# A change to a kernel

A Trainium2 kernel in Tile for eight cores. Each change is traced through the code before it is run; then its result is given, and at the end why.

## The inputs

From the reference program:

~~~python
kernel_name = 'mk_flamingo_gated_d2_seqx_r8_33f818'
~~~

The reference program's inputs, by name, type and shape, before any split over the cores:

~~~text
x: bfloat16 [64, 64, 128]
ctx_1024: bfloat16 [64, 64, 128]
g_xattn: bfloat16 [2]
g_ffn: bfloat16 [2]
L0_xattn_Wg: bfloat16 [128, 8]
L0_xattn_bg: bfloat16 [8]
L0_xattn_W1: bfloat16 [8, 128, 512]
L0_xattn_b1: bfloat16 [8, 512]
L0_xattn_W2: bfloat16 [8, 512, 128]
L0_xattn_b2: bfloat16 [8, 128]
L0_ffn_gate_w: bfloat16 [32, 128]
L0_ffn_gate_bias: bfloat16 [32]
L0_ffn_w_gate: bfloat16 [32, 64, 128]
L0_ffn_w_up: bfloat16 [32, 64, 128]
L0_ffn_w_down: bfloat16 [32, 128, 64]
L0_ffn_sh_gate: bfloat16 [128, 128]
L0_ffn_sh_up: bfloat16 [128, 128]
L0_ffn_sh_down: bfloat16 [128, 128]
L1_xattn_W_Q: bfloat16 [128, 128]
L1_xattn_b_Q: bfloat16 [128]
L1_xattn_W_K: bfloat16 [128, 128]
L1_xattn_b_K: bfloat16 [128]
L1_xattn_W_V: bfloat16 [128, 128]
L1_xattn_b_V: bfloat16 [128]
L1_xattn_W_O: bfloat16 [128, 128]
L1_xattn_b_O: bfloat16 [128]
L1_ffn_W1: bfloat16 [512, 128]
L1_ffn_b1: bfloat16 [512]
L1_ffn_W2: bfloat16 [128, 512]
L1_ffn_b2: bfloat16 [128]
~~~

## The kernel

This version passes the check below. Parts that the changes do not touch are left out, as marked.

~~~python
import contextlib
import concourse.bass as bass
import concourse.tile as tile
from concourse import mybir
from concourse.kernels.custom_comms.mesh import tile_mesh_allgather_device
BF = mybir.dt.bfloat16
HF = mybir.dt.float16
F32 = mybir.dt.float32
ALU = mybir.AluOpType
ACT = mybir.ActivationFunctionType
AX = mybir.AxisListType
GROUPS = [list(range(8))]
BIG = 3.0e38
NH = 2
TH = 2
HT = 256
LEAD = 3000.0
TICK, PHASE = 3413.0, 1850.0
PLA, PLB = "CCCCCCCC", "CCCCCCCC"
LEADG = 3000.0
LEAD3 = 0.0
LEAD4 = 0.0
NM = 4
NB = 4
class Bank:
    def __init__(self, vid, shadow, steps=()):
        self.vid, self.shadow, self.steps = vid, shadow, steps
    def _step(self, method, *args, **kw):
        return Bank(self.vid, getattr(self.shadow, method)(*args, **kw), self.steps + ((method, args, kw),))
    def __getitem__(self, key):
        return self._step("__getitem__", key)
    def __getattr__(self, name):
        if name in ("rearrange", "bitcast", "unsqueeze", "broadcast_to"):
            return lambda *args, **kw: self._step(name, *args, **kw)
        return getattr(self.shadow, name)
    def real(self, bank):
        for method, args, kw in self.steps:
            bank = getattr(bank, method)(*args, **kw)
        return bank
class Engine:
    def __init__(self, sched, name, eng):
        self.sched, self.name = sched, name
    def __getattr__(self, method):
        def call(*args, **kw):
            self.sched.add([(self.name, method)], args, kw)
        return call
class Schedule:
    LAT = {"PE": 200, "DVE": 130, "ACT": 140, "POOL": 90, "SP": 60}
    SELF = {"PE": 0, "DVE": 127, "ACT": 110, "POOL": 101, "SP": 0}
    TABLE = {"Silu": "silu", "Exp": "exp", "Gelu": "gelu"}
    def __init__(self, engines):
        self.engines = engines
        self.ops, self.hist, self.nv, self.kind, self.lead, self.parts = [], {}, 0, {}, 0.0, None
    def bank(self, shadow, kind):
        self.nv += 1
        self.kind[self.nv] = kind
        return Bank(self.nv, shadow)
# ... lines 58 to 61 left out
        row = 1
# ... lines 63 to 103 left out
    @contextlib.contextmanager
    def fuse(self):
        self.parts = []
        yield
        parts, self.parts = self.parts, None
        self.record(parts)
    def add(self, alts, args, kw):
        alts = [(x[0], x[1], x[2] if len(x) > 2 else kw) for x in alts]
        if self.parts is not None:
            self.parts.append((alts, args))
        else:
            self.record([(alts, args)])
    def record(self, parts):
# ... lines 117 to 119 left out
        for alts, args in parts:
# ... lines 121 to 148 left out
            else:
                for e, m, k in alts:
                    x = op["alts"].setdefault(e, [0, []])
                    x[0] = max(x[0], self.cost(e, m, k, w + r))
                    x[1].append((m, args, k))
            if eng == "PE":
                op["weight"] += kw["out"].free_size() * kw["lhsT" if "lhsT" in kw else "in_"].partition_size() / 128
            acc = method == "matmul" and not kw["start"]
            for ap, wr in [(a, False) for a in r] + [(a, True) for a in w]:
                b = self.box(ap)
                if method == "matmul" and wr and kw["start"]:
                    b = (b[0] // 32 * 32, -(-b[1] // 32) * 32, 0, 1 << 20)
                vid = getattr(ap, "vid", None)
                if vid:
                    op["vids"].add(vid)
                me.append((vid or ap.tensor.name, b, wr, acc and wr))
        pe = op["eng"] == "PE"
        for name, b, wr, ac in me:
            for j, b2, wr2, ac2 in self.hist.get(name, []):
                bank = name in self.kind and (self.ops[j]["eng"] == "PE") != pe
                if (wr or wr2) and not (ac and ac2) and b[0] < b2[1] and b2[0] < b[1] and (bank or (b[2] < b2[3] and b2[2] < b[3])):
                    op["pred"][j] = True
        for name, b, wr, ac in me:
            self.hist.setdefault(name, []).append((i, b, wr, ac))
        self.ops.append(op)
    def lat(self, a, ea, eb):
        if a["dma"]:
            return 900
        return self.SELF[ea] if ea == eb else self.LAT[ea]
    def run(self, banks, pools):
# ... lines 179 to 181 left out
        for op in ops:
            for j in op["pred"]:
                succ[j].append(op["i"])
            for v in op["vids"]:
                uses[v] = uses.get(v, 0) + 1
# ... lines 187 to 197 left out
        for op in ops:
            if not left[op["i"]]:
                for e in op["alts"]:
                    avail[e].append(op["i"])
        dma_free = hw_free = 0.0
        table = None
        order = []
        held, idle, place = {}, {b: 0.0 for b in range(len(banks))}, {}
        count = {}
        lane, nd = [0.0] * 8, 0
        def claim(i):
            need = [v for v in ops[i]["vids"] if v not in place]
            if not need:
                return 0.0, []
            allowed, keep = pools[self.kind[need[0]]]
            can = sorted((idle[b], b) for b in allowed if b in idle)
            if len(can) < len(need) + keep:
                return None
            return can[len(need) - 1][0], list(zip(need, [b for _, b in can]))
        while len(order) < len(ops):
            best = None
            for e, lst in avail.items():
                cand, short = [], []
                for i in lst:
                    cl = claim(i)
                    if cl is None:
                        short.append(i)
                        continue
                    t = max(free[e], ready[i], cl[0])
                    if ops[i]["table"] and ops[i]["table"] != table:
                        t += 1283
                    alts = ops[i]["alts"]
                    if len(alts) > 1:
                        mine = t + alts[e][0]
                        if any(max(free[x] + sum(ops[j]["alts"][x][0] for j in avail[x] if prio[j] > prio[i] and ready[j] <= t and (x == "DVE" or len(ops[j]["alts"]) == 1)),
                                   ready[i]) + alts[x][0] < mine for x in alts if x != e):
                            continue
                    cand.append((t, i, cl[1]))
                if short:
                    top = max(short, key=lambda i: prio[i])
# ... lines 238 to 245 left out
            op = ops[i]
            if op["table"]:
                table = op["table"]
            for x in op["alts"]:
                avail[x].remove(i)
# ... lines 251 to 258 left out
            free[e] = end = t + dur
            if op["dma"] and e == "POOL":
                free[e] = t + 510
                end = max(dma_free, t + 1500) + op["dma"] + 3000
# ... lines 263 to 274 left out
            for v in op["vids"]:
                uses[v] -= 1
                held[v] = max(held.get(v, 0.0), end + self.LAT[e])
                if not uses[v]:
                    idle[place[v]] = held[v]
            order.append(i)
            for k in succ[i]:
                left[k] -= 1
                if not left[k]:
                    for x in ops[k]["alts"]:
                        avail[x].append(k)
                    ready[k] = max((ops[j]["end"] + 0 for j in ops[k]["pred"] if "end" in ops[j]), default=0.0)
                ready[k] = max(ready[k], end + self.lat(op, e, ops[k]["eng"]))
            op["end"] = end
        real = lambda a: a.real(banks[place[a.vid]][:]) if isinstance(a, Bank) else a
# ... lines 290 to 294 left out
def input_shard_spec():
    ax = ("core_a", "core_b", "hbm")
    return {"x": (ax, None, None), "ctx_1024": (ax, None, None)}
def kernel(tc, ins, outs):
# ... lines 299 to 301 left out
    with contextlib.ExitStack() as st:
        cst = st.enter_context(tc.sbuf_pool(name="cst", bufs=1))
        pp = st.enter_context(tc.psum_pool(name="pp", bufs=1))
        banks = [pp.tile([128, 512], F32, name="ps%d" % i, tag="ps%d" % i) for i in range(8)]
        turn = {}
        sch = Schedule({"DVE": nc.vector, "ACT": nc.scalar, "POOL": nc.gpsimd, "PE": nc.tensor, "SP": nc.sync})
        V, S, G, PE, SP = [Engine(sch, n, e) for n, e in sch.engines.items()]
        def bank(kind, dt=F32):
            b = sch.bank(banks[0][:], kind)
            return b if dt == F32 else b.bitcast(dt)
        big = bigt = lambda dt=F32: bank("big", dt)
        sm = lambda dt=F32: bank("sm", dt)
        ya = lambda: bank("ya")
        def yacc():
            return ya()[:, 0:HT].rearrange("p (t d) -> p t d", d=128)
        def c(shape, dt, name):
            return cst.tile(shape, dt, name=name, tag=name)
        works = {}
        def w(shape, dt, name, bufs=2):
            k = turn.get(name, 0)
            turn[name] = k + 1
            key = "%s_%d" % (name, k % bufs)
            if key not in works:
                works[key] = c(shape, dt, key)
            return works[key]
        man = contextlib.ExitStack()
        man.enter_context(tc.manual_schedule(engines=None))
# ... lines 329 to 335 left out
        brow = c([1, 4, 128], BF, "brow")
        SP.dma_start(out=brow[0:1, 0, 0:8], in_=ins["L0_xattn_bg"].unsqueeze(0))
        w1 = c([128, 8, 512], BF, "w1")
        w1p = c([128, 8, 512], HF, "w1p")
        for g in range(4):
            SP.dma_start(out=w1[:, 2 * g:2 * g + 2, :], in_=ins["L0_xattn_W1"][2 * g:2 * g + 2].rearrange("e d f -> d e f"))
        G.dma_start(out=w1p[127:128, :, :], in_=ins["L0_xattn_b1"].unsqueeze(0))
        kx = c([128, NH * NB, 2, 2, 64], HF, "kx")
        vb = c([128, 64, 2, 9], HF, "vb")
        selc = c([128, 2, 2], F32, "selc")
        msc = c([128, 4], F32, "msc")
# ... lines 347 to 349 left out
        bqe = c([1, 2, 4, 2, 16], BF, "bqe")
        nmx = [c([128, 2, 4, 32], HF, "nmx%d" % h) for h in range(NH)]
        onesl = c([1, 512], BF, "onesl")
        onesrow = c([1, 128], BF, "onesrow")
        def make_identity_(t):
            V.memset(t[:], 0.0)
            G.affine_select(out=t[:], in_=t[:], compare_op=ALU.not_equal, fill=1.0, base=0, pattern=[[-1, 128]], channel_multiplier=1)
        dummy = c([128, 2], F32, "dummy")
        V.memset(dummy[:], 0.0)
        warm = c([128, 512], HF, "warm")
        V.memset(warm[:].bitcast(F32), 0.0)
        V.memset(onesrow[:], 1.0)
        V.memset(onesl[:], 1.0)
        V.memset(bke[:], 0.0)
        V.memset(bqe[:], 0.0)
        S.activation(out=dummy[:, 1:2], in_=dummy[:, 0:1], func=ACT.Silu)
        ident = c([128, 128], BF, "ident")
        make_identity_(ident)
        tm = c([128, 128], BF, "tm")
        G.affine_select(out=tm[:], in_=ident[:], compare_op=ALU.not_equal, fill=-1.0, base=-127, pattern=[[0, 128]], channel_multiplier=1)
        identh = c([128, 128], HF, "identh")
        make_identity_(identh)
        mhalf = c([128, TH], F32, "mhalf")
        V.memset(mhalf[:], -0.5)
# ... lines 374 to 397 left out
        for wT, n in ((wgT, "w_gate"), (wuT, "w_up")):
            flip(wT[:, 0:2048].unsqueeze(1), ins["L0_ffn_" + n].rearrange("e i d -> (e i) d"))
        for wT, m in ((wgT, "sh_gate"), (wuT, "sh_up")):
            flip(wT[:, 2048:2176].unsqueeze(1), ins["L0_ffn_" + m])
        flip(wdT[:, 16:17, :], ins["L0_ffn_sh_down"])
        f1r = c([128, 512], BF, "f1r")
        flip(f1r[:].unsqueeze(1), ins["L1_ffn_W1"])
        f2r = c([128, 512], BF, "f2r")
        flip(f2r[:].rearrange("p (c e) -> p c e", c=4), ins["L1_ffn_W2"])
        def wd_prep():
            for k in range(4):
                G.tensor_copy(out=wdc[:, 4 * k:4 * k + 4, :], in_=wdn[:].rearrange("p (q c) -> p c q", c=16)[:, 4 * k:4 * k + 4, :])
            flip(wdT[:, 0:16, :], wdc[:].rearrange("p c q -> p (c q)"))
        wd_prep()
        def small_loads():
            G.dma_start(out=g_s[:, 0:2], in_=ins["g_xattn"].partition_broadcast(128))
            G.dma_start(out=gw_s[0:32, :], in_=ins["L0_ffn_gate_w"])
            G.dma_start(out=g_s[:, 2:4], in_=ins["g_ffn"].partition_broadcast(128))
            G.dma_start(out=gb_s[:], in_=ins["L0_ffn_gate_bias"].partition_broadcast(128))
            G.dma_start(out=gw_s[32:36, :], in_=ins["L1_ffn_b1"].rearrange("(c p) -> c p", p=128))
            for be, n in ((bke, "b_K"), (bqe, "b_Q")):
                for e in range(2):
                    G.dma_start(out=be[0:1, e, :, 0, :], in_=ins["L1_xattn_" + n].rearrange("(g e c) -> e g c", g=4, e=2)[e].unsqueeze(0))
            for i, n in ((3, "xattn_b_V"), (1, "xattn_b_O"), (2, "ffn_b2")):
                G.dma_start(out=brow[0:1, i, :], in_=ins["L1_" + n].unsqueeze(0))
        small_loads()
        ev_dve = lambda o, i: V.tensor_copy(out=o, in_=i)
        ev_act = lambda o, i: S.copy(out=o, in_=i)
        ev_any = lambda o, i: sch.add([("DVE", "tensor_copy"), ("ACT", "copy")], (), dict(out=o, in_=i))
        ev_q = lambda o, i, b: sch.add([("DVE", "tensor_scalar", dict(out=o, in0=i, scalar1=b, scalar2=None, op0=ALU.add)),
                                        ("ACT", "activation", dict(out=o, in_=i, func=ACT.Identity, bias=b))], (), None)
        ev_k = lambda o, i, m, b: sch.add([("ACT", "activation", dict(out=o, in_=i, func=ACT.Identity, scale=m, bias=b)),
                                           ("DVE", "tensor_scalar", dict(out=o, in0=i, scalar1=m, scalar2=b, op0=ALU.mult, op1=ALU.add))], (), None)
        mult = lambda **kw: sch.add([("DVE", "tensor_tensor"), ("POOL", "tensor_tensor")], (), dict(op=ALU.mult, **kw))
        NT = NH * TH
        wps = ya()
        def keep_warm(n):
            for _ in range(n):
                PE.matmul(out=wps[:], lhsT=warm[:, 0:128], rhs=warm[:], start=True, stop=True)
# ... lines 437 to 440 left out
        lnk = [0]
        def ln_stats(src, pieces=False):
            stt = stp[lnk[0] % 4]
            lnk[0] += 1
            mv = w([128, TH, 2], F32, "bnmv", 3)
            rs = w([128, TH], F32, "bnrs", 3)
            for t in range(TH):
                V.bn_stats(out=stt[:, t, 0:6], in_=src[:, t, :])
            for t in range(TH):
                V.bn_aggr(out=mv[:, t, :], in_=stt[:, t, :])
            G.tensor_tensor(out=rs[:], in0=mv[:, :, 1], in1=mhalf[:], op=ALU.pow)
            return mv, rs
        def ln_norm(src, st_, one=False):
            mv, rs = st_
            xh = w([128, TH, 128], HF, "xh")
            for t in range(TH):
                V.tensor_scalar(out=xh[:, t, :], in0=src[:, t, :], scalar1=mv[:, t, 0:1], scalar2=rs[:, t:t + 1],
                                                                                    op0=ALU.subtract, op1=ALU.mult)
            if one:
                V.memset(xh[:, :, 127:128], 1.0)
            return xh
        def tpose(srcs, get=None):
            dt = srcs[0].dtype
            idt = ident if dt == BF else identh
            p = (get or sm)(dt)
            pv = p[:].rearrange("p (n m) -> p n m", m=128)
            k, m = srcs[0].shape
            for i, s_ in enumerate(srcs):
                PE.transpose(out=pv[0:m, i, 0:k], in_=s_, identity=idt[0:k, 0:k])
            return pv[0:m, 0:len(srcs), 0:k]
        def ln_T(xh, get=None):
            return tpose([xh[:, t, :] for t in range(TH)], get)
        def ln_ev(ps, nm, ev):
            xT = w([128, TH, 128], HF, "xT" + nm)
            ev(xT[:], ps)
            return xT[:].rearrange("p t m -> p (t m)")
# ... lines 477 to 480 left out
        for t in range(NT):
            PE.matmul(out=lgv[:, t, :], lhsT=ctxT[:, 0, HT * (t // TH) + t % TH:HT * (t // TH + 1):2], rhs=wg_s[:], start=True, stop=False)
            PE.matmul(out=lgv[:, t, :], lhsT=onesrow[:], rhs=brow[0:1, 0, 0:8], start=False, stop=True)
        xh1 = [None, None]
        xh1[0] = ln_norm(x_s[:, 0, :, :], st1[0], True)
        def fold(e):
            p = big()
            PE.matmul(out=p[:], lhsT=tm[:], rhs=w1[:, e, :], start=True, stop=True)
            ev_any(w1p[0:127, e, :], p[0:127, :])
        lg = c([128, NT, 8], F32, "lg")
        V.tensor_copy(out=lg[:], in_=lgv)
# ... lines 492 to 494 left out
        V.tensor_copy(out=m8b[:, :, 0:2], in_=m8[:, :, 0:2])
        sm2 = c([128, NT], F32, "sm2")
        V.tensor_tensor(out=sm2[:], in0=m8[:, :, 0], in1=m8[:, :, 1], op=ALU.add)
        ex = c([128, NT, 8], F32, "ex")
        V.scalar_tensor_tensor(out=ex[:], in0=sm2[:].unsqueeze(2).broadcast_to([128, NT, 8]), scalar=-0.5, in1=lg[:], op0=ALU.mult, op1=ALU.add)
        S.activation(out=ex[:], in_=ex[:], func=ACT.Tanh)
        lgr = c([128, NT, 8], F32, "lgr")
        for t in range(NT):
            V.match_replace(out=lgr[:, t, :], in_to_replace=m8b[:, t, :], in_values=lg[:, t, :], imm_value=-BIG)
        msk = c([128, NT, 8], F32, "msk")
        V.tensor_tensor(out=msk[:], in0=lg[:], in1=lgr[:], op=ALU.not_equal)
        V.scalar_tensor_tensor(out=msk[:], in0=ex[:], scalar=1.0, in1=msk[:], op0=ALU.add, op1=ALU.mult)
        xT1 = [None, None]
        p = ln_T(xh1[0])
        xT1[0] = ln_ev(p, "1", ev_dve)
        c1r = c([128, NT, 8, 16], HF, "c1r")
        V.tensor_scalar(out=c1r[:], in0=msk[:].unsqueeze(3).broadcast_to([128, NT, 8, 16]), scalar1=0.5, scalar2=None, op0=ALU.mult)
        cb1 = c([128, NT, 128], HF, "cb1")
        p = tpose([c1r[:, t, :, :].rearrange("p e r -> p (e r)") for t in range(NT)])
        ev_any(cb1[:], p)
        for e in range(8):
            fold(e)
        xh1[1] = ln_norm(x_s[:, 1, :, :], st1[1], True)
        p = ln_T(xh1[1])
        xT1[1] = ln_ev(p, "1", ev_any)
        keep_warm(1)
        tg = c([128, 4], F32, "tg")
        G.memset(wke[:], 0.0)
        G.memset(wqe[:], 0.0)
        for h in range(NH):
            G.memset(nmx[h][:], 0.0)
        sv_ = selc[:].rearrange("p e h -> p (e h)")
        G.tensor_tensor(out=sv_, in0=ident[:, 16:20], in1=ident[:, 52:56], op=ALU.add)
        G.tensor_tensor(out=sv_, in0=sv_, in1=ident[:, 88:92], op=ALU.add)
        G.tensor_tensor(out=sv_, in0=sv_, in1=ident[:, 124:128], op=ALU.add)
        G.memset(vb[:], 0.0)
        for hh in range(2):
            G.memset(vb[64 * hh:64 * hh + 64, :, hh, 8:9], 1.0)
        w1f = w1p[:].rearrange("p e f -> p (e f)")
        def table(func, after, lead=1e6):
            sch.lead = lead
            S.activation(out=dummy[:, 1:2], in_=after, func=func)
            sch.lead = 0.0
        every = [c([128, 8, TH * 128], BF, "every%d" % h) for h in range(NH)]
        x1 = c([128, NH, TH, 128], F32, "x1")
        def moe1(h, plan):
            yv = yacc()
            cb = cb1[:, h * TH:(h + 1) * TH, :].rearrange("p t m -> p (t m)").unsqueeze(1).broadcast_to([128, 2, HT])
            pend = []
            def second():
                q, hs = pend.pop(0)
                for f in range(2):
                    for t in range(TH):
                        PE.matmul(out=yv[:, t, :], lhsT=hs[:, f, t * 128:(t + 1) * 128], rhs=w2[:, 2 * q + f, :], start=False,
                                  stop=(q == 15 and f == 1), skip_group_check=True)
            fin = []
            def finish():
                a, b = fin.pop(0)
                mult(out=a[:], in0=b[:], in1=cb)
            for q in range(16):
                hp = big()
                hv = hp[:].rearrange("p (f t) -> p f t", f=2)
                for f in range(2):
                    PE.matmul(out=hv[:, f, :], lhsT=w1f[:, 2 * q + f::32], rhs=xT1[h], start=True, stop=True)
                if q == 1:
                    for t in range(TH):
                        PE.matmul(out=yv[:, t, :], lhsT=cb1[:, h * TH + t, :], rhs=b2r[:], start=(t == 0), stop=False, skip_group_check=True)
                hs = w([128, 2, HT], HF, "hs", 16)
                old = len(fin)
                if plan[q] == "D":
                    V.scalar_tensor_tensor(out=hs[:], in0=hv, scalar=0.0, in1=cb, op0=ALU.max, op1=ALU.mult)
                else:
                    hr = w([128, 2, HT], HF, "hr", 12)
                    S.activation(out=hr[:], in_=hv, func=ACT.Relu)
                    if True:
                        fin.append((hs, hr))
                yield
                if old:
                    finish()
                pend.append((q, hs))
                if len(pend) > 4:
                    second()
# ... lines 577 to 583 left out
            for t in range(TH):
                if h == 1 and t == 1:
                    for k in range(NH):
                        G.tensor_copy(out=every[k][:, 0, 0:2], in_=x1[:, 1, 0, 0:2])
                V.scalar_tensor_tensor(out=x1[:, h, t, :], in0=yv[:, t, :], scalar=tg[:, 0:1], in1=x_s[:, h, t, :], op0=ALU.mult, op1=ALU.add)
        x2 = c([128, NH, TH, 128], F32, "x2")
        gwT = c([128, 36], BF, "gwT")
        def prep2():
            ev_act(gwT[:].unsqueeze(1), tpose([gw_s[:]], bigt))
            yield
        gbh = c([128, 32], F32, "gbh")
        V.tensor_scalar(out=gbh[:], in0=gb_s[:], scalar1=0.5, scalar2=None, op0=ALU.add)
        def gate2(h, out):
# ... lines 597 to 610 left out
            for t in range(TH):
                PE.matmul(out=lv[:, t, :], lhsT=xT[:, t * 128:(t + 1) * 128], rhs=gwT[:, 0:32], start=True, stop=True)
            out.append(xT)
            yield
            sc = w([128, TH, 32], F32, "sc")
            S.activation(out=sc[:], in_=lv, func=ACT.Tanh, scale=0.5)
            yield
            sb = w([128, TH, 32], F32, "sb")
            V.scalar_tensor_tensor(out=sb[:], in0=sc[:], scalar=0.5, in1=gbh[:].unsqueeze(1).broadcast_to([128, TH, 32]), op0=ALU.mult, op1=ALU.add)
            V.tensor_scalar(out=sc[:], in0=sc[:], scalar1=0.5, scalar2=0.5, op0=ALU.mult, op1=ALU.add)
            yield
            sv = sb[:].rearrange("p t (g a b) -> p (t g) a b", a=2, b=2)
            NG = TH * 8
# ... lines 624 to 651 left out
            V.tensor_tensor(out=mk[:].rearrange("p t (g a) -> p (t g) a", a=4), in0=sb[:].rearrange("p t (g a) -> p (t g) a", a=4),
                            in1=gr[:].rearrange("p t g -> p (t g)").unsqueeze(2).broadcast_to([128, NG, 4]), op=ALU.mult)
            yield
            e8 = w([128, TH, 8], F32, "e8")
# ... lines 656 to 663 left out
            yield
            V.tensor_tensor(out=er[:], in0=er[:], in1=sc[:], op=ALU.mult)
            yield
            s2 = w([128, TH], F32, "s2")
            V.tensor_reduce(out=s2[:], in_=er[:], axis=AX.X, op=ALU.add)
            yield
            V.tensor_scalar(out=s2[:], in0=s2[:], scalar1=1e-20, scalar2=0.4, op0=ALU.add, op1=ALU.mult)
            yield
            V.reciprocal(out=s2[:], in_=s2[:])
            yield
            c2r = w([128, TH, 32, 4], HF, "c2r")
            V.tensor_tensor(out=c2r[:], in0=er[:].unsqueeze(3).broadcast_to([128, TH, 32, 4]), in1=s2[:].unsqueeze(2).unsqueeze(3).broadcast_to([128, TH, 32, 4]), op=ALU.mult)
            yield
            p = tpose([c2r[:, t, :, :].rearrange("p e r -> p (e r)") for t in range(TH)])
            yield
            yield
            cb2 = w([128, TH, 128], HF, "cb2")
            ev_dve(cb2[:], p)
            out.append(cb2[:].rearrange("p t m -> p (t m)").unsqueeze(1).broadcast_to([128, 2, HT]))
        def moe2(h, xT, cb2, plan, last=None):
            yv = yacc()
# ... lines 685 to 687 left out
            def second():
                oi, c0, n, aw = pend.pop(0)
                for k in range(n):
                    for t in range(TH):
                        PE.matmul(out=yv[:, t, :], lhsT=aw[:, k, t * 128:(t + 1) * 128], rhs=wdT[:, c0 + k, :],
                                  start=(oi == 0 and k == 0 and t == 0), stop=(oi == 8), skip_group_check=True)
            def finish():
                a, b, d = fin.pop(0)
                (V.tensor_tensor(out=a[:], in0=b, in1=d[:], op=ALU.mult) if isinstance(b, Bank) else mult(out=a[:], in0=b, in1=d[:]))
            for oi, (c0, c1_) in enumerate(order):
                n = c1_ - c0
                guv = [bank("m%d" % h)[:].rearrange("p (k t) -> p k t", k=2) for _ in range(2)]
                for i, wT in enumerate((wgT, wuT)):
                    for k in range(n):
                        PE.matmul(out=guv[i][:, k, :], lhsT=(wT[:, c0 + k:2048:16] if c0 < 16 else wT[:, 2048:2176]), rhs=xT, start=True, stop=True)
                sg = w([128, 2, HT], HF, "sg", 11)
                S.activation(out=sg[:, 0:n, :], in_=guv[0][:, 0:n, :], func=ACT.Silu)
                if oi == 8 and last is not None:
                    last(sg)
                aw = w([128, 2, HT], HF, "aw", 11)
                if c0 == 16:
                    yield
                    V.tensor_tensor(out=aw[:, 0:n, :], in0=guv[1][:, 0:n, :], in1=sg[:, 0:n, :], op=ALU.mult)
                    yield
                else:
                    av = w([128, 2, HT], HF, "av", 11)
                    how = plan[oi - 1]
                    if how == "C":
                        uh = w([128, 2, HT], HF, "uh", 11)
                        S.copy(out=uh[:], in_=guv[1])
                    yield
                    if len(fin) > 1:
                        finish()
                        yield
                    mult(out=av[:], in0=(uh if how == "C" else sg)[:], in1=cb2)
                    fin.append((aw, guv[1], av) if how == "M" else (aw, av[:], sg))
                    yield
                pend.append((oi, c0, n, aw))
                if len(pend) > 3:
                    second()
# ... lines 728 to 734 left out
            for t in range(TH):
                V.scalar_tensor_tensor(out=x2[:, h, t, :], in0=yv[:, t, :], scalar=tg[:, 2:3], in1=x1[:, h, t, :], op0=ALU.mult, op1=ALU.add)
        cdup = c([128, 8, 2, 64], BF, "cdup")
        G.tensor_copy(out=cdup[:], in_=ctxT[:].rearrange("p a (b k) -> p b a k", k=64).broadcast_to([128, 8, 2, 64]))
        def prep3a():
            for wt, i in ((wke, 0), (wqe, 2)):
                G.tensor_copy(out=wt[:, :, :, 0, :], in_=wqkvo[:, i, :].rearrange("p (g e c) -> p e g c", g=4, e=2))
            V.tensor_reduce(out=msc[:], in_=ident[:].rearrange("p (g x d) -> p x g d", x=4, d=8), axis=AX.XY, op=ALU.add)
        bcol = c([128, 4], F32, "bcol")
        kb = c([128, 2, 2], F32, "kb")
        bvb = c([128, 128], BF, "bvb")
        obb = c([128, 2, 128], F32, "obb")
        def prep3b():
            bp = big()
            for i, be in enumerate((bke, bqe)):
                for e in range(2):
                    PE.matmul(out=bp[:, 2 * i + e:2 * i + e + 1], lhsT=be[0:1, e].rearrange("p g z c -> p (g z c)"), rhs=onesl[:, 0:1],
                              start=(i + e == 0), stop=True, skip_group_check=True)
            V.tensor_copy(out=bcol[:], in_=bp[:, 0:4])
            for e in range(2):
                V.scalar_tensor_tensor(out=kb[:, e, :], in0=msc[:, 0:2], scalar=bcol[:, e:e + 1], in1=selc[:, e, :], op0=ALU.mult, op1=ALU.add)
            bp = big()
            PE.matmul(out=bp[:, 0:128], lhsT=brow[0:1, 3, :], rhs=onesrow[:], start=True, stop=True)
            ev_any(bvb[:], bp[:, 0:128])
            bp = big()
            PE.matmul(out=bp[:, 0:128], lhsT=bvb[:], rhs=wqkvo[:, 3, :], start=True, stop=False, skip_group_check=True)
            PE.matmul(out=bp[:, 0:128], lhsT=onesrow[:], rhs=brow[0:1, 1, :], start=False, stop=True, skip_group_check=True)
            PE.matmul(out=bp[:, 128:256], lhsT=onesrow[:], rhs=brow[0:1, 2, :], start=False, stop=True, skip_group_check=True)
            for i in range(2):
                S.activation(out=obb[:, i, :], in_=bp[:, 128 * i:128 * i + 128], func=ACT.Copy, scale=tg[:, 2 * i + 1:2 * i + 2])
        def prep3():
            prep3a()
            prep3b()
            yield
            for e in range(2):
                kp = big()
                PE.matmul(out=kp[:], lhsT=wke[:, e].rearrange("p g z c -> p (g z c)"), rhs=ctxT[:, 0, :], start=True, stop=True)
                yield
                yield
                for i in range(2):
                    ev_k(kx[:, :, e, i, :], kp[:].rearrange("p (b k) -> p b k", k=64), msc[:, i:i + 1], kb[:, e, i:i + 1])
                    yield
                    yield
            for b4 in range(2):
                vp = big()
                for b in range(4):
                    bb = b4 * 4 + b
                    PE.matmul(out=vp[:, b * 128:(b + 1) * 128], lhsT=cdup[:, bb].rearrange("p a k -> p (a k)"), rhs=wqkvo[:, 1, :],
                              start=(b == 0), stop=(b == 3), skip_group_check=True)
                vv = vp[:].rearrange("p (bj h d) -> p bj h d", bj=32, h=2)
                yield
                for hh in range(2):
                    S.copy(out=vb[64 * hh:64 * hh + 64, b4 * 32:(b4 + 1) * 32, hh, 0:8], in_=vv[64 * hh:64 * hh + 64, :, hh, :])
                yield
        x3 = c([128, NH, TH, 128], F32, "x3")
        x2b = c([128, NH, TH, 128], F32, "x2b")
        x3b = c([128, NH, TH, 128], F32, "x3b")
        def attn_q(h, out):
            xv = x2[:, h, :, :]
            G.tensor_tensor(out=x2b[:, h], in0=xv, in1=obb[:, 0:1].broadcast_to([128, TH, 128]), op=ALU.add)
            qps = ya()
            qpv = qps[:].rearrange("p (e m) -> p e m", e=2)
            st_ = ln_stats(xv)
            yield
            yield
            xh = ln_norm(xv, st_)
            yield
            p = ln_T(xh)
            yield
            xT = ln_ev(p, "3", ev_dve)
            yield
            xb = xT.rearrange("p (t b j) -> p b t j", t=TH, b=NB)
            for e in range(2):
                PE.matmul(out=qpv[:, e, :], lhsT=wqe[:, e].rearrange("p g z c -> p (g z c)"), rhs=xb, start=(e == 0), stop=False, skip_group_check=True)
            yield
            q0 = w([128, 2, NB, 64], HF, "q0")
            for e in range(2):
                ev_q(q0[:, e].rearrange("p b q -> p (b q)"), qpv[:, e], bcol[:, 2 + e:3 + e])
            yield
            nm = w([128, 2, 4, 4], HF, "nm")
            for g0 in (0, 2):
                sps = [big() for g in range(2)]
                for e in range(2):
                    for a in range(2):
                        with sch.fuse():
                            for b in (2 * a, 2 * a + 1):
                                for g in (g0, g0 + 1):
                                    PE.matmul(out=sps[g - g0][64 * (b % 2):64 * (b % 2) + 64, (2 * a + e) * 128:(2 * a + e + 1) * 128],
                                              lhsT=q0[32 * g:32 * g + 32, e, b, :], rhs=kx[32 * g:32 * g + 32, h * NB + b, e].rearrange("p i k -> p (i k)"),
                                              start=True, stop=True, skip_group_check=True, tile_position=(32 * g, 64 * (b % 2)))
                yield
                for g in (g0, g0 + 1):
                    V.tensor_reduce(out=nm[:, :, g, :], in_=sps[g - g0][:].rearrange("p (a x k) -> p a x k", a=2, k=64), axis=AX.X, op=ALU.max, negate=True)
                    yield
            for g in ():
                V.tensor_reduce(out=nm[:, :, g, :], in_=sps[g][:].rearrange("p (a x k) -> p a x k", a=2, k=64), axis=AX.X, op=ALU.max, negate=True)
                yield
            V.tensor_copy(out=nmx[h][:, :, :, 16:32], in_=nm[:].rearrange("p a g x -> p a (g x)").unsqueeze(2).broadcast_to([128, 2, 4, 16]))
            yield
            for e in range(2):
                for bp in range(2):
                    PE.matmul(out=qpv[:, e, bp * 128:(bp + 1) * 128], lhsT=nmx[h][:, bp].rearrange("p g x -> p (g x)"), rhs=identh[:],
                              start=False, stop=True, skip_group_check=True)
            yield
            qx = w([128, 2, NB, 64], HF, "qx")
            for e in range(2):
                ev_q(qx[:, e].rearrange("p b q -> p (b q)"), qpv[:, e], bcol[:, 2 + e:3 + e])
            out.append(qx)
            yield
        def attn_s(h, qx):
            cT = w([128, TH, NB, 32], HF, "cT")
            cs = big()
            for g0 in (0, 2):
                sps = [big() for g in range(2)]
                for b in range(NB):
                    for e in range(2):
                        with sch.fuse():
                            for g in (g0, g0 + 1):
                                PE.matmul(out=sps[g - g0][:].rearrange("p (a e b q) -> p a e b q", a=2, e=2, b=2)[:, b // 2, e, b % 2, :],
                                          lhsT=kx[32 * g:32 * g + 32, h * NB + b, e].rearrange("p i k -> p (i k)"),
                                          rhs=qx[32 * g:32 * g + 32, e, b, :], start=True, stop=True, skip_group_check=True, tile_position=(32 * g, 0))
                yield
                for g in (g0, g0 + 1):
                    pT = w([128, 2, 2, 2, 64], HF, "pT", 8)
                    S.activation(out=pT[:].rearrange("p a e b q -> p (a e b q)"), in_=sps[g - g0][:], func=ACT.Exp, scale=float(8.0 ** -0.5))
                    if h == 1 and g == 3:
                        table(ACT.Gelu, pT[:, 0, 0, 0, 0:1])
                    for a in range(2):
                        for e in range(2):
                            with sch.fuse():
                                for b in range(2):
                                    k = 2 * g + e
                                    PE.matmul(out=cs[64 * b:64 * b + 64, 144 * a + 18 * k:144 * a + 18 * k + 18], lhsT=pT[:, a, e, b, :],
                                              rhs=vb[:, (h * NB + 2 * a + b) * 8 + k].rearrange("p h d -> p (h d)"), start=(k == 0 and a == 0), stop=True,
                                              skip_group_check=True, tile_position=(0, 64 * b))
                yield
            yield
            cv = cs[:, 0:288].rearrange("p (n d) -> p n d", d=9)
            rc = w([128, 32], F32, "rc", 2)
            cr = w([128, 32, 8], HF, "cr", 2)
            V.reciprocal(out=rc[:], in_=cv[:, :, 8])
            V.tensor_tensor(out=cr[:], in0=cv[:, :, 0:8], in1=rc[:].unsqueeze(2).broadcast_to([128, 32, 8]), op=ALU.mult)
            crv = cr[:].rearrange("p (a n) d -> p a (n d)", a=2)
            p = tpose([crv[:, a] for a in range(2)])
            for a in range(2):
                ev_any(cT[:, :, 2 * a:2 * a + 2, :].rearrange("p t b j -> p b t j"), p[:, a, :].rearrange("p (b t j) -> p b t j", b=2, t=TH))
            yield
            ov = sm()
            o2 = ov[:, 0:HT].rearrange("p (t d) -> p t d", t=TH)
            for t in range(TH):
                PE.matmul(out=o2[:, t, :], lhsT=cT[:, t].rearrange("p b j -> p (b j)"), rhs=wqkvo[:, 3, :], start=(t == 0), stop=True, skip_group_check=True)
            yield
            for t in range(TH):
                V.scalar_tensor_tensor(out=x3[:, h, t, :], in0=o2[:, t, :], scalar=tg[:, 1:2], in1=x2b[:, h, t, :], op0=ALU.mult, op1=ALU.add)
            yield
        f1T = c([128, 512], BF, "f1T")
        f2T = c([128, 512], BF, "f2T")
        def prep4():
            ones_f = c([128, 128], F32, "ones_f")
            G.memset(ones_f[:], 1.0 / 65536.0)
            asum = c([128, 2], F32, "asum")
            for i, src in enumerate((f1r, f2r)):
                ab = w([128, 512], BF, "ab")
                S.activation(out=ab[:], in_=src[:], func=ACT.Abs, accum_out=asum[:, i:i + 1])
                yield
            scp = big()
            PE.matmul(out=scp[:, 0:2], lhsT=ones_f[:], rhs=asum[:], start=True, stop=True)
            yield
            thr = c([128, 4], F32, "thr")
            V.tensor_scalar(out=thr[:, 0:2], in0=scp[:, 0:2], scalar1=1e-8, scalar2=0.5, op0=ALU.max, op1=ALU.mult)
            V.tensor_scalar(out=thr[:, 2:4], in0=scp[:, 0:2], scalar1=1e-8, scalar2=-0.5, op0=ALU.max, op1=ALU.mult)
            yield
            for i, (src, ft) in enumerate(((f1r, f1T), (f2r, f2T))):
                neg = w([128, 512], BF, "neg")
                for o, k, op in ((neg, 2 + i, ALU.is_lt), (ft, i, ALU.is_gt)):
                    G.tensor_scalar(out=o[:], in0=src[:], scalar1=thr[:, k:k + 1], scalar2=None, op0=op)
                G.tensor_tensor(out=ft[:], in0=ft[:], in1=neg[:], op=ALU.subtract)
                yield
        mine = [c([128, TH, 128], BF, "mine%d" % h) for h in range(NH)]
        of = out.rearrange("b s d -> (b s) d").rearrange("(r h p t) d -> h r p t d", r=8, h=NH, t=TH)
        def ffn(h):
            xv = x3[:, h, :, :]
            G.tensor_tensor(out=x3b[:, h], in0=xv, in1=obb[:, 1:2].broadcast_to([128, TH, 128]), op=ALU.add)
            st_ = ln_stats(xv)
            yield
            yield
            xh = ln_norm(xv, st_)
            yield
            p = ln_T(xh)
            yield
            xT = ln_ev(p, "4", ev_dve)
            yield
            gh = w([128, 4, HT], HF, "gh")
            for f in range(4):
                hp = big()
                PE.matmul(out=hp[:, 0:HT], lhsT=f1T[:, f * 128:(f + 1) * 128], rhs=xT, start=True, stop=True)
                S.activation(out=gh[:, f, :], in_=hp[:, 0:HT], func=ACT.Gelu, bias=gwT[:, 32 + f:33 + f])
            ov = yacc()
            for f in range(4):
                for t in range(TH):
                    PE.matmul(out=ov[:, t, :], lhsT=gh[:, f, t * 128:(t + 1) * 128], rhs=f2T[:, f * 128:(f + 1) * 128], start=(f == 0 and t == 0), stop=(f == 3), skip_group_check=True)
            yield
            V.scalar_tensor_tensor(out=mine[h][:], in0=ov, scalar=tg[:, 3:4], in1=x3b[:, h, :, :], op0=ALU.mult, op1=ALU.add)
        def send(h):
            tile_mesh_allgather_device(tc, every[h][:], mine[h][:].rearrange("p t d -> p (t d)"), "R p f -> S p R f", replica_groups=GROUPS)
            for r in range(0, 8, 4):
                (nc.sync if r else nc.scalar).dma_start(out=of[h, r:r + 4].rearrange("r p t d -> p r (t d)"), in_=every[h][:, r:r + 4, :])
        def ahead(g, lead):
            while True:
                sch.lead = lead
                r = next(g, "end")
                sch.lead = 0.0
                if r == "end":
                    return
                yield
        def step(g, n=1):
            for _ in range(n):
                if next(g, "end") == "end":
                    return False
            return True
        def chain(*gs):
            for g in gs:
                yield from g
        def run(*gs):
            for g in gs:
                while step(g):
                    pass
        def weave(main, *sides):
            q = 0
            due = [0.0] * len(sides)
            while step(main):
                for i, (g, q0_, n) in enumerate(sides):
                    if q >= q0_:
                        due[i] += n
                        while due[i] >= 1:
                            step(g)
                            due[i] -= 1
                q += 1
        def late(n, f):
            for _ in range(n):
                yield
            f()
        def early():
            S.activation(out=tg[:], in_=g_s[:], func=ACT.Tanh)
        ax = chain(prep2(), ahead(prep4(), LEAD4), ahead(prep3(), LEAD3))
        weave(ahead(moe1(0, "DAPDAPADPADAPADA"), LEAD), (late(6, early), 0, 1), (ax, 5, 0.5))
        ga, gb = [], []
        g0 = ahead(gate2(0, ga), LEAD + LEADG)
        weave(moe1(1, "DAPDAPADPADAPADA"), (g0, 0, 1), (ax, 0, 0.7))
        run(g0, ax)
        g1 = ahead(gate2(1, gb), LEADG)
        weave(ahead(moe2(0, *ga, plan=PLA), LEAD), (g1, 0, 1.5))
        run(g1)
        qa, qb = [], []
        a0 = ahead(attn_q(0, qa), LEAD)
        weave(moe2(1, *gb, plan=PLB, last=lambda sg: table(ACT.Exp, sg[:, 0, 0:1])), (a0, 0, 0.6))
        run(a0)
        a1 = attn_q(1, qb)
# ... lines 993 to 1000 left out
        short = (0, 1, 2, 3, 4, 5)
        sch.run(banks, {"big": (short, 1), "m0": (short, 1), "m1": (short[:NM], 0), "sm": (short, 0), "ya": ((6, 7), 0)})
        man.close()
        send(0)
        send(1)
~~~

## The check

Each version is built for the chip and then run in the instruction-level simulator with its race detector on. The run must end, and the outputs must be finite and agree with the reference within bounds. A version can fail by a data race, a semaphore race, a deadlock, NaN or inf, wrong values, a read of memory that it has not written, or a refusal by the build. The simulator fills memory that was never written with NaN and refuses most reads of bytes that still belong to an earlier tile. Tile gives a tile its slot at its first write; tiles of one tag take their slots in the order in which the code first writes them, while other ready work may be reordered; a deadlock over slots is found when the kernel is built.

## Change 1, to the kernel above

~~~diff
--- before.py
+++ after.py
@@ -811,74 +811,70 @@
             for e in range(2):
                 ev_q(q0[:, e].rearrange("p b q -> p (b q)"), qpv[:, e], bcol[:, 2 + e:3 + e])
             yield
-            nm = w([128, 2, 4, 4], HF, "nm")
-            for g0 in (0, 2):
-                sps = [big() for g in range(2)]
-                for e in range(2):
-                    for a in range(2):
+            qx = w([128, 2, NB, 64], HF, "qx")
+            out.append(qx)
+            for a in range(2):
+                nm = w([128, 4, 4], HF, "nm", 4)
+                sps = [big() for k in range(2)]
+                for g2 in range(2):
+                    for e in range(2):
                         with sch.fuse():
                             for b in (2 * a, 2 * a + 1):
-                                for g in (g0, g0 + 1):
-                                    PE.matmul(out=sps[g - g0][64 * (b % 2):64 * (b % 2) + 64, (2 * a + e) * 128:(2 * a + e + 1) * 128],
+                                for k in range(2):
+                                    g = 2 * k + g2
+                                    PE.matmul(out=sps[k][64 * (b % 2):64 * (b % 2) + 64, (2 * g2 + e) * 128:(2 * g2 + e + 1) * 128],
                                               lhsT=q0[32 * g:32 * g + 32, e, b, :], rhs=kx[32 * g:32 * g + 32, h * NB + b, e].rearrange("p i k -> p (i k)"),
                                               start=True, stop=True, skip_group_check=True, tile_position=(32 * g, 64 * (b % 2)))
                 yield
-                for g in (g0, g0 + 1):
-                    V.tensor_reduce(out=nm[:, :, g, :], in_=sps[g - g0][:].rearrange("p (a x k) -> p a x k", a=2, k=64), axis=AX.X, op=ALU.max, negate=True)
+                for k in range(2):
+                    V.tensor_reduce(out=nm[:, 2 * k:2 * k + 2, :], in_=sps[k][:].rearrange("p (a x k) -> p a x k", a=2, k=64), axis=AX.X, op=ALU.max, negate=True)
                     yield
-            for g in ():
-                V.tensor_reduce(out=nm[:, :, g, :], in_=sps[g][:].rearrange("p (a x k) -> p a x k", a=2, k=64), axis=AX.X, op=ALU.max, negate=True)
-                yield
-            V.tensor_copy(out=nmx[h][:, :, :, 16:32], in_=nm[:].rearrange("p a g x -> p a (g x)").unsqueeze(2).broadcast_to([128, 2, 4, 16]))
-            yield
-            for e in range(2):
-                for bp in range(2):
-                    PE.matmul(out=qpv[:, e, bp * 128:(bp + 1) * 128], lhsT=nmx[h][:, bp].rearrange("p g x -> p (g x)"), rhs=identh[:],
+                V.tensor_copy(out=nmx[h][:, a, :, 16:32], in_=nm[:].rearrange("p g x -> p (g x)").unsqueeze(1).broadcast_to([128, 4, 16]))
+                yield
+                for e in range(2):
+                    PE.matmul(out=qpv[:, e, a * 128:(a + 1) * 128], lhsT=nmx[h][:, a].rearrange("p g x -> p (g x)"), rhs=identh[:],
                               start=False, stop=True, skip_group_check=True)
-            yield
-            qx = w([128, 2, NB, 64], HF, "qx")
-            for e in range(2):
-                ev_q(qx[:, e].rearrange("p b q -> p (b q)"), qpv[:, e], bcol[:, 2 + e:3 + e])
-            out.append(qx)
-            yield
+                yield
+                for e in range(2):
+                    ev_q(qx[:, e, 2 * a:2 * a + 2].rearrange("p b q -> p (b q)"), qpv[:, e, a * 128:(a + 1) * 128], bcol[:, 2 + e:3 + e])
+                yield
         def attn_s(h, qx):
             cT = w([128, TH, NB, 32], HF, "cT")
-            cs = big()
-            for g0 in (0, 2):
-                sps = [big() for g in range(2)]
-                for b in range(NB):
-                    for e in range(2):
-                        with sch.fuse():
-                            for g in (g0, g0 + 1):
-                                PE.matmul(out=sps[g - g0][:].rearrange("p (a e b q) -> p a e b q", a=2, e=2, b=2)[:, b // 2, e, b % 2, :],
-                                          lhsT=kx[32 * g:32 * g + 32, h * NB + b, e].rearrange("p i k -> p (i k)"),
-                                          rhs=qx[32 * g:32 * g + 32, e, b, :], start=True, stop=True, skip_group_check=True, tile_position=(32 * g, 0))
-                yield
-                for g in (g0, g0 + 1):
-                    pT = w([128, 2, 2, 2, 64], HF, "pT", 8)
-                    S.activation(out=pT[:].rearrange("p a e b q -> p (a e b q)"), in_=sps[g - g0][:], func=ACT.Exp, scale=float(8.0 ** -0.5))
-                    if h == 1 and g == 3:
-                        table(ACT.Gelu, pT[:, 0, 0, 0, 0:1])
-                    for a in range(2):
+            for a in range(2):
+                sps = [big() for k in range(2)]
+                for g2 in range(2):
+                    for b in range(2):
                         for e in range(2):
                             with sch.fuse():
+                                for k in range(2):
+                                    g = 2 * k + g2
+                                    PE.matmul(out=sps[k][:].rearrange("p (g e b q) -> p g e b q", g=2, e=2, b=2)[:, g2, e, b, :],
+                                              lhsT=kx[32 * g:32 * g + 32, h * NB + 2 * a + b, e].rearrange("p i k -> p (i k)"),
+                                              rhs=qx[32 * g:32 * g + 32, e, 2 * a + b, :], start=True, stop=True, skip_group_check=True, tile_position=(32 * g, 0))
+                yield
+                cs = big()
+                for k in range(2):
+                    pT = w([128, 2, 2, 2, 64], HF, "pT", 8)
+                    S.activation(out=pT[:].rearrange("p g e b q -> p (g e b q)"), in_=sps[k][:], func=ACT.Exp, scale=float(8.0 ** -0.5))
+                    if h == 1 and a == 1 and k == 1:
+                        table(ACT.Gelu, pT[:, 0, 0, 0, 0:1])
+                    for g2 in range(2):
+                        for e in range(2):
+                            n = 4 * k + 2 * g2 + e
+                            with sch.fuse():
                                 for b in range(2):
-                                    k = 2 * g + e
-                                    PE.matmul(out=cs[64 * b:64 * b + 64, 144 * a + 18 * k:144 * a + 18 * k + 18], lhsT=pT[:, a, e, b, :],
-                                              rhs=vb[:, (h * NB + 2 * a + b) * 8 + k].rearrange("p h d -> p (h d)"), start=(k == 0 and a == 0), stop=True,
+                                    PE.matmul(out=cs[64 * b:64 * b + 64, 18 * n:18 * n + 18], lhsT=pT[:, g2, e, b, :],
+                                              rhs=vb[:, (h * NB + 2 * a + b) * 8 + n].rearrange("p h d -> p (h d)"), start=(n == 0), stop=True,
                                               skip_group_check=True, tile_position=(0, 64 * b))
                 yield
-            yield
-            cv = cs[:, 0:288].rearrange("p (n d) -> p n d", d=9)
-            rc = w([128, 32], F32, "rc", 2)
-            cr = w([128, 32, 8], HF, "cr", 2)
-            V.reciprocal(out=rc[:], in_=cv[:, :, 8])
-            V.tensor_tensor(out=cr[:], in0=cv[:, :, 0:8], in1=rc[:].unsqueeze(2).broadcast_to([128, 32, 8]), op=ALU.mult)
-            crv = cr[:].rearrange("p (a n) d -> p a (n d)", a=2)
-            p = tpose([crv[:, a] for a in range(2)])
-            for a in range(2):
-                ev_any(cT[:, :, 2 * a:2 * a + 2, :].rearrange("p t b j -> p b t j"), p[:, a, :].rearrange("p (b t j) -> p b t j", b=2, t=TH))
-            yield
+                cv = cs[:, 0:144].rearrange("p (n d) -> p n d", d=9)
+                rc = w([128, 16], F32, "rc", 4)
+                cr = w([128, 16, 8], HF, "cr", 4)
+                V.reciprocal(out=rc[:], in_=cv[:, :, 8])
+                V.tensor_tensor(out=cr[:], in0=cv[:, :, 0:8], in1=rc[:].unsqueeze(2).broadcast_to([128, 16, 8]), op=ALU.mult)
+                p = tpose([cr[:].rearrange("p n d -> p (n d)")])
+                ev_any(cT[:, :, 2 * a:2 * a + 2, :].rearrange("p t b j -> p b t j"), p[:, 0, :].rearrange("p (b t j) -> p b t j", b=2, t=TH))
+                yield
             ov = sm()
             o2 = ov[:, 0:HT].rearrange("p (t d) -> p t d", t=TH)
             for t in range(TH):
~~~

### Trace

1. The diff, in order.
 - `attn_q`: `qx` is allocated and appended to `out` before its writes. The loop over `g0` becomes a loop over `a`. `nm` shrinks to [128,4,4] with four buffers.
 - `sps` becomes two "big" banks indexed by `k`, with `g = 2 * k + g2`, and columns `(2 * g2 + e) * 128`.
 - The reduce writes `nm[:, 2 * k:2 * k + 2, :]`. The `nmx` copy, the correction matmuls into `qpv` and `ev_q` are done per `a`.
 - `attn_s`: the same loop over `a`; `sps[k]` holds two values of `g`. `cs` is one bank per `a` with 144 columns. `rc`, `cr`, `tpose` and the `cT` evacuation are per `a`. The `Gelu` table load moves to `a == 1 and k == 1`.

2. Shapes of the max path. A bank has 512 fp32 columns. For `g2=0,e=0` columns are 0 to 127, for `g2=1,e=1` they are 384 to 511, so the bank is filled exactly. The view `"p (a x k)"` with a=2, k=64 gives x=4, which is (e,i), and its outer index is `g2`. For k=0 the reduce writes `nm` rows g=0,1; for k=1 it writes g=2,3. Each nm element is written before the copy. The copy's source is [128,16] unsqueezed to [128,4,16], and the target `nmx[h][:, a, :, 16:32]` is [128,4,16]. These agree.

3. Does the correction accumulate properly? `qpv` gets `start=(e == 0)` once at the q matmuls. The correction has `start=False`, in columns that those matmuls wrote, so the bits are set and the values add. For a=0 columns 0:128 of both e are corrected and read by `ev_q`; for a=1 columns 128:256. The a=1 matmul and the a=0 evacuation share a bank but different engines. `bank = name in self.kind and (self.ops[j]["eng"] == "PE") != pe` makes a predecessor for any column, and the Trainium skill page on PSUM wants exactly such bank-level separation. Nothing clears the bits in between.

4. The early `out.append(qx)`: is `qx` read before it is written? `run(a0)` drains the first generator before anything printed uses `qa`. The use of `qb` lies in the lines left out near the end, so it is not judged. `qx` halves cover a=0 as b=0,1 and a=1 as b=2,3, and `attn_s` reads `2 * a + b`, all written.

5. The context path. `n = 4 * k + 2 * g2 + e` runs 0 to 7, which equals `2 * g + e` with g=2k+g2, so the `vb` index is unchanged. Columns 18n to 18n+17 end at 143, and `cv` reads 0:144 as 16 by 9. `start=(n == 0)` fires for b=0 on partitions 0-63 and for b=1 on 64-127; these are different quadrants, so neither clears the other. All later writes are `start=False` on clear bits, so they overwrite. `cr` is 16 by 8 = 128 columns, transposed into one 128-column slot, and the `b t j` split is 2·2·32 = 128. The new-name buffers are written in full. `ev_any` reads PSUM on DVE or ACT, both legal.

6. Banks. `attn_s` holds two `sps` and then one `cs`, which is three of the six short banks, with `keep` 1; before it held `cs` and two `sps`. The demand does not grow per pass, and `sm` still takes one. No cycle shows. The Gelu load reads the last `pT` of h=1, after its Exp.

7. Row tiles in the new `sps` banks, `attn_q`. The operands `q0[32 * g:32 * g + 32, ...]` have K=32 and `tile_position=(32 * g, 64 * (b % 2))`. Before the change `sps[g - g0]` held a single g, so each bank was written by one row tile only. Now with a=0:
 - g2=0: bank `sps[0]` from row 0, `sps[1]` from row 64, for e=0 and e=1.
 - g2=1: bank `sps[0]` from row 32, `sps[1]` from row 96.
 Does anything stand between row 0 and row 32 on `sps[0]`? The last fused group with g2=0 is (0,0), (64,0), (0,64), (64,64). The next group begins (32,0) into `sps[0]`, partitions 0-63, four matmuls after (0,0). No reader is needed between them, since the reduce comes after both g2 trips.

8. The same in `attn_s`. `kx` gives 128 columns, so every output covers all four quadrants with `tile_position=(32 * g, 0)`. For a=0, the last pair of g2=0 (b=1,e=1) is row 0 into `sps[0]`, row 64 into `sps[1]`. The next pair is row 32 into `sps[0]`, row 96 into `sps[1]`. Only one matmul, on another row group, lies between two writes to the same bank and quadrants. Each streams 64 columns.

9. Could that be held apart? The fuse groups keep the paired rows 0 and 64 in separate banks, so inside a group nothing collides. Across groups, `start=True` boxes overlap, so `op["pred"][j] = True` orders the emission; but `SELF["PE"]` is 0 and both sit on the TensorE queue, so only queue order results. The Trainium skill page on TensorE says that matmuls on distinct row groups run concurrently with starts about 4 ns apart; ordered starts and ends do not stop the overlap. The Trainium skill page on PSUM says different row tiles may not access one bank at the same time, that software must synchronise them, and that such pairs of one tiling mode in one bank and quadrant raise a collision at four or more columns. Here there are 128 and 64 columns. No printed line adds a wait. Tile gives two TensorE instructions only queue order, an exception that its own safety claim names for row tiles sharing a bank.

10. Could unrelated PE work always be placed between? The schedule may interleave other ready matmuls between groups, but nothing demands it. Four transitions per `a` pair and head (two in `attn_q`, two in `attn_s`, one per bank) would each need separating.

11. Weighing. Indices, accumulation bits, shapes and bank counts hold. The fault that stands is the sharing of one PSUM bank by row tiles 32·2k and 32·(2k+1) with no ordering beyond the queue, first met in `attn_q`. The expected failure is a PSUM bank conflict flagged as a race. The remaining doubt is whether the detector sees overlap between two TensorE writes.

Verdict before the run: it fails with a data race (chance of passing: 27 in 100).

### Result

The version failed with a data race.

~~~text
concourse.bass_interp.WorkerRaceCondition: Worker process crashed during simulation: 1 (exit code 1), 2 (exit code 1), 3 (exit code 1), 4 (exit code 1), 5 (exit code 1), 6 (exit code 1), 7 (exit code 1), 8 (exit code 1)
Worker 1 raised bass_rust.PsumBankConflict: PSUM bank conflict (core 0): PE WRITE(ps5_105) and the earlier PE WRITE(ps5_105) both use PSUM bank 5, partitions 0-31, and nothing orders them: the earlier instruction is PE instruction #801 and engine PE is only synchronized with PE instructions through #715. PSUM collision: two Tensor Engine matmuls from different row tiles (stationary operands at SBUF partitions 0 and 32, tiling mode 32x64) write the same PSUM bank quadrant (partitions 0-63 and 0-63) without ordering. The PE array runs different row tiles of one tiling mode concurrently; on trn2  [cut]
Prior Instruction I-1095 :  PE Matmult out=[dt.float32@ps5_105_set+128:[[512, 64], [1, 128]]] in=[dt.float16@kx_116_set+128:[[2048, 32], [1, 128]], dt.float16@q0_0_303_set+256:[[512, 32], [1, 64]]] start_tensor_calc=True stop_tensor_calc=True tile_size=(32, 64) tile_position=(0, 0) ldweights=False  layer=timed_kernel
Current Instruction I-1099 :  PE Matmult out=[dt.float32@ps5_105_set+256:[[512, 64], [1, 128]]] in=[dt.float16@kx_116_set+65536:[[2048, 32], [1, 128]], dt.float16@q0_0_303_set+16384:[[512, 32], [1, 64]]] start_tensor_calc=True stop_tensor_calc=True tile_size=(32, 64) tile_position=(32, 0) ldweights=False  layer=timed_kernel
Prior Instruction Traceback:
File "kernel.py", line 998, in kernel
sch.run(banks, {"big": (short, 1), "m0": (short, 1), "m1": (short[:NM], 0), "sm": (short, 0), "ya": ((6, 7), 0)})
File "kernel.py", line 293, in run
getattr(self.engines[e], method)(*map(real, args), **{k: real(v) for k, v in kw.items()})
~~~

## Trying a fix

Steps 7 and 8 found it: prior I-1095 at tile_position (0, 0) and current I-1099 at (32, 0) write ps5_105, bank 5, unordered. Both attn_q and attn_s therefore need one g per bank. The message is cut after "on trn2".

~~~diff
--- before.py
+++ after.py
@@ -816,18 +816,17 @@
             for a in range(2):
                 nm = w([128, 4, 4], HF, "nm", 4)
-                sps = [big() for k in range(2)]
-                for g2 in range(2):
+                for g0 in (0, 2):
+                    sps = [big() for k in range(2)]
                     for e in range(2):
                         with sch.fuse():
                             for b in (2 * a, 2 * a + 1):
-                                for k in range(2):
-                                    g = 2 * k + g2
-                                    PE.matmul(out=sps[k][64 * (b % 2):64 * (b % 2) + 64, (2 * g2 + e) * 128:(2 * g2 + e + 1) * 128],
+                                for g in (g0, g0 + 1):
+                                    PE.matmul(out=sps[g - g0][64 * (b % 2):64 * (b % 2) + 64, e * 128:(e + 1) * 128],
                                               lhsT=q0[32 * g:32 * g + 32, e, b, :], rhs=kx[32 * g:32 * g + 32, h * NB + b, e].rearrange("p i k -> p (i k)"),
                                               start=True, stop=True, skip_group_check=True, tile_position=(32 * g, 64 * (b % 2)))
-                yield
-                for k in range(2):
-                    V.tensor_reduce(out=nm[:, 2 * k:2 * k + 2, :], in_=sps[k][:].rearrange("p (a x k) -> p a x k", a=2, k=64), axis=AX.X, op=ALU.max, negate=True)
                     yield
+                    for g in (g0, g0 + 1):
+                        V.tensor_reduce(out=nm[:, g, :], in_=sps[g - g0][:, 0:256].rearrange("p (x k) -> p x k", k=64), axis=AX.X, op=ALU.max, negate=True)
+                        yield
                 V.tensor_copy(out=nmx[h][:, a, :, 16:32], in_=nm[:].rearrange("p g x -> p (g x)").unsqueeze(1).broadcast_to([128, 4, 16]))
                 yield
@@ -842,29 +841,29 @@
             cT = w([128, TH, NB, 32], HF, "cT")
             for a in range(2):
-                sps = [big() for k in range(2)]
-                for g2 in range(2):
+                pTs = []
+                for g0 in (0, 2):
+                    sps = [big() for k in range(2)]
                     for b in range(2):
                         for e in range(2):
                             with sch.fuse():
-                                for k in range(2):
-                                    g = 2 * k + g2
-                                    PE.matmul(out=sps[k][:].rearrange("p (g e b q) -> p g e b q", g=2, e=2, b=2)[:, g2, e, b, :],
+                                for g in (g0, g0 + 1):
+                                    PE.matmul(out=sps[g - g0][:, 0:256].rearrange("p (e b q) -> p e b q", e=2, b=2)[:, e, b, :],
                                               lhsT=kx[32 * g:32 * g + 32, h * NB + 2 * a + b, e].rearrange("p i k -> p (i k)"),
                                               rhs=qx[32 * g:32 * g + 32, e, 2 * a + b, :], start=True, stop=True, skip_group_check=True, tile_position=(32 * g, 0))
-                yield
+                    yield
+                    for g in (g0, g0 + 1):
+                        pT = w([128, 2, 2, 64], HF, "pT", 8)
+                        S.activation(out=pT[:].rearrange("p e b q -> p (e b q)"), in_=sps[g - g0][:, 0:256], func=ACT.Exp, scale=float(8.0 ** -0.5))
+                        if h == 1 and a == 1 and g == 3:
+                            table(ACT.Gelu, pT[:, 0, 0, 0:1])
+                        pTs.append(pT)
+                    yield
                 cs = big()
-                for k in range(2):
-                    pT = w([128, 2, 2, 2, 64], HF, "pT", 8)
-                    S.activation(out=pT[:].rearrange("p g e b q -> p (g e b q)"), in_=sps[k][:], func=ACT.Exp, scale=float(8.0 ** -0.5))
-                    if h == 1 and a == 1 and k == 1:
-                        table(ACT.Gelu, pT[:, 0, 0, 0, 0:1])
-                    for g2 in range(2):
-                        for e in range(2):
-                            n = 4 * k + 2 * g2 + e
-                            with sch.fuse():
-                                for b in range(2):
-                                    PE.matmul(out=cs[64 * b:64 * b + 64, 18 * n:18 * n + 18], lhsT=pT[:, g2, e, b, :],
-                                              rhs=vb[:, (h * NB + 2 * a + b) * 8 + n].rearrange("p h d -> p (h d)"), start=(n == 0), stop=True,
-                                              skip_group_check=True, tile_position=(0, 64 * b))
+                with sch.fuse():
+                    for n in range(8):
+                        for b in range(2):
+                            PE.matmul(out=cs[64 * b:64 * b + 64, 18 * n:18 * n + 18], lhsT=pTs[n // 2][:, n % 2, b, :],
+                                      rhs=vb[:, (h * NB + 2 * a + b) * 8 + n].rearrange("p h d -> p (h d)"), start=(n == 0), stop=True,
+                                      skip_group_check=True, tile_position=(0, 64 * b))
                 yield
                 cv = cs[:, 0:144].rearrange("p (n d) -> p n d", d=9)
~~~

Each score bank now holds one g in 256 columns, so only one row tile writes it before its reader; the split over a stays. More bank claims are made. Fusing the sixteen cs matmuls keeps a cs bank from being held while further sps banks are needed. Eight smaller pT buffers cover one head. The remaining risk is the scheduler's left-out handling of a larger fused group or bank shortage; a pass is likely. Chance of passing: 85 in 100.

The patched version passed the check.

The run confirms that both functions build, run and agree with the reference with one g per score bank; it was not run on a chip. The fault is cured. One g per bank is one cure and not the only one: a wait between the two row tiles' writes would also order them. Given up are half of each score bank, the paired reduces and Exps, and the overlap of early `cs` matmuls with later Exps. That fused group is order beyond what this fault needs. "keeps a cs bank from being held while further sps banks are needed" is true only within one `a`. The `attn_s` hunk was not tested alone.

## Why change 1 failed

The deciding rule is in the Trainium skill page on PSUM: different row tiles may not access one bank at the same time, and software must synchronise them; queue order does not. The kernel before the change was protected by `sps[g - g0]`, one g per bank, with a reduce or Exp reading it before reuse. A chip would be harmed too: that page measured error 1004 at four or more columns, and these write 128.

The trace in hindsight. The forecast was right. Steps 7 and 9 decided it and hold: the row tiles named in step 7 are the reported pair, and step 9 supplied the rule. The result settles the doubt in step 11 about whether the detector sees two TensorE writes. The `attn_s` pair of step 8 was never shown failing, since the failing simulation stopped at `attn_q`; the patched version separates both pairs. The trace named no second fault, and the run of the patched version showed none.

To carry over. When a change regroups row-tiled matmuls, list for each PSUM bank every first coordinate of `tile_position` that writes it before its reader. If two of one tiling mode differ, disjoint columns and TensorE queue order do not protect them; separate banks or a wait between the writes does. The message and the measurement are for a shared quadrant; the vendor's rule names the whole bank.
